# A change to a kernel

A Trainium2 kernel in raw Bass. Each change is traced through the code before it is run; then its result is given, and at the end why.

## The inputs

The reference program's inputs, by name, type and shape:

~~~text
x: float32 [3125, 32]
src: int32 [100000]
dst: int32 [100000]
edge_attr_4: float32 [100000, 4]
edge_weight: float32 [100000]
L2_gnn_conv_w: float32 [3, 8, 32, 32]
L2_gnn_conv_b: float32 [3, 8, 32]
L2_gnn_wc: float32 [3, 3, 32]
L2_gnn_bg: float32 [3, 4, 32]
L3_gnn_W1: float32 [64, 64]
L3_gnn_b1: float32 [64]
L3_gnn_W2: float32 [64, 128]
L3_gnn_b2: float32 [128]
L3_gnn_W3: float32 [128, 64]
L3_gnn_b3: float32 [64]
L3_gnn_W4: float32 [64, 32]
L3_gnn_b4: float32 [32]
~~~

## The kernel

This version passes the check below. Parts that the changes do not touch are left out, as marked.

~~~python
from contextlib import ExitStack, contextmanager
import concourse.bass as bass
from concourse import mybir
F32, I32, U32, BF16 = mybir.dt.float32, mybir.dt.int32, mybir.dt.uint32, mybir.dt.bfloat16
I16, U8 = mybir.dt.int16, mybir.dt.uint8
ALU, ACT, AX = mybir.AluOpType, mybir.ActivationFunctionType, mybir.AxisListType
N, E, D = 3125, 100000, 32
P = 128
HI = -(-N // P)
NPAD = HI * P
RUN = -(-(N + E) // P)
DMA_TILES, HOT_TILES = 21, 16
CT = DMA_TILES + HOT_TILES
SETS = (DMA_TILES, DMA_TILES, DMA_TILES - HOT_TILES)
CHUNKS = -(-(RUN + 1) // CT)
COLS = CHUNKS * CT
HOT = HOT_TILES * P
BANK = 512
HOT_BANKS = HOT // BANK
RING, ACT_RING = 8, 3
# ... lines 21 to 26 stand in the diff
ID_BITS = 17
ID_MASK = (1 << ID_BITS) - 1
KEY_BIAS = 64
# ... lines 30 to 33 left out
DST_BLOCKS = 5
DST_GROUPS = HI // DST_BLOCKS
DST_NODES = DST_BLOCKS * P
BUCKETS = DST_GROUPS * HI
FILLS = BUCKETS + 3 * DST_GROUPS
TILE, QUADS, STEPS1 = BANK, 4, 58
SUBS = TILE // P
TILES = QUADS * STEPS1
SLOTS = TILES * TILE
PER = SLOTS // P
SUBTILES, STEP_SUBS = TILES * SUBS, QUADS * SUBS
CHUNK = QUADS * TILE
FILLER = BUCKETS * P + KEY_BIAS
TABLE_BLOCKS = HI
BLOCK_BITS, BLOCK_BYTES = 5, 4 * D * 2
GROUP_BIT = SUBS * BLOCK_BITS
assert HI % DST_BLOCKS == 0 and E + BUCKETS * (P - 1) + DST_GROUPS * (TILE - P) <= SLOTS
assert EF + FILLS <= SORT and FILLER < 16256
def expected_step(i):
    first, last = (b * (E // BUCKETS + P // 2) // TILE for b in (i, i + 1))
# ... lines 54 to 69 left out
def program(nc, x, src, dst, edge_weight, conv_w, conv_b, wc, bg, W1, b1, W2, b2, W3, b3, W4, b4, out):
# ... lines 71 to 90 left out
    hot_index_dram = nc.dram_tensor("hot_index_dram", [len(SETS), CHUNKS * HOT_TILES, P], I16, kind="Internal").ap()
# ... lines 92 to 105 left out
    def chain(engine, sem):
        count = [0]
        def link(instruction):
            count[0] += 1
            instruction.then_inc(sem, 1)
            engine.wait_ge(sem, count[0])
        return link
    with ctx:
        def sb(name, shape, dt=F32, stack=ctx):
            return stack.enter_context(nc.sbuf_tensor(name, shape, dt))
        dst_col = sb("dst_col", [P, SUBTILES])
        w_col = sb("w_col", [P, SUBTILES])
# ... lines 118 to 120 left out
        end_row = [None, sb("end_row1", [P, HI], U32)]
        fix_row = [None, sb("fix_row1", [P, 1], U32)]
        whole = [None, sb("whole1", [D, P])]
        best_row = sb("best_row", [P, BUCKETS], U32)
        bucket_steps = sb("bucket_steps", [1, BUCKETS], I32)
# ... lines 126 to 131 stand in the diff
        ends = sb("ends", [P, HI, D])
        spare = sb("spare", [P, HI, D])
        parts = sb("parts", [P, TABLE_BLOCKS, 4, D], BF16)
        stat = sb("stat", [P, 4, HI])
        node_f = sb("node_f", [P, HI])
        minus_node = sb("minus_node", [P, HI])
        identity = sb("identity", [P, P])
        sum_parts = sb("sum_parts", [SPLIT, D], BF16)
        minus_parts = sb("minus_parts", [SPLIT, D], BF16)
        def split_rows(link, of, cols=slice(0, HI)):
            left, of = spare[:, cols, :], of[:, cols, :]
# ... lines 143 to 147 left out
        with ExitStack() as own:
# ... lines 149 to 154 left out
            with phase("loaded", "iota_done", "padded", "vec", "keyed", "x_cleared", "stored") as (
# ... lines 156 to 170 left out
                def _(pool):
# ... lines 172 to 174 left out
                    pool.affine_select(out=identity[:, :], in_=identity[:, :], compare_op=ALU.not_equal, fill=1.0,
                                       base=0, pattern=[[-1, P]], channel_multiplier=1).then_inc(padded, 1)
# ... lines 177 to 240 left out
        with ExitStack() as own:
# ... lines 242 to 245 left out
            turned = own.enter_context(nc.psum_tensor("turned", [P, SORT], F32))
            load_t = own.enter_context(nc.psum_tensor("load_t", [P, SORT], F32))
# ... lines 248 to 276 left out
            def sort_tensor(pe, turn_ready, turned_done, copied, swapped=None, load_turned=None, load_moved=None):
                for n in range(turns):
                    pe.wait_ge(turn_ready, n + 1)
                    if n:
                        pe.wait_ge(copied, n)
                    turn_blocks(turned, ping[0]).then_inc(turned_done, 1)
                    if swapped:
                        pe.wait_ge(swapped, STAGES_BEFORE[n])
                        if n:
                            pe.wait_ge(load_moved, n)
                        turn_blocks(load_t, load[STAGES_BEFORE[n] % 2]).then_inc(load_turned, 1)
# ... lines 288 to 369 left out
            key_rows = sb("key_rows", [STEPS1, QUADS, TILE], I32, own)
            weight_rows = sb("weight_rows", [STEPS1, QUADS, TILE], F32, own)
# ... lines 372 to 384 left out
            count0 = sb("count0", [P, BUCKETS], F32, own)
            fill = sb("fill", [P, BUCKETS], F32, own)
            fill_int = sb("fill_int", [P, BUCKETS], I32, own)
            filled = sb("filled", [P, BUCKETS], F32, own)
            base = sb("base", [P, BUCKETS + 1], F32, own)
# ... lines 390 to 406 left out
            tmp = sb("tmp", [P, COLS], F32, own)
            hot_cols = sb("hot_cols", [P, 1, HOTS], F32, own)
            hot_rows = sb("hot_rows", [P, 1, len(HOT_PARTS), P], I16, own)
            ends_in = [sb(f"ends_in{o}", [P, EF], I32, own) for o in range(2)]
            low = sb("low", [P, EF], I32, own)
            high = sb("high", [P, EF], I32, own)
            low16 = sb("low16", [P, EF], BF16, own)
            high16 = sb("high16", [P, EF], BF16, own)
            EB = 20
# ... lines 416 to 435 stand in the diff
            hist = own.enter_context(nc.psum_tensor("hist", [P, BANK], F32))
            sums = own.enter_context(nc.psum_tensor("sums", [P, BANK], F32))
            full_t = own.enter_context(nc.psum_tensor("full_t", [P, BANK], F32))
            out_of_order = [of[:, :].bitcast(I32) for of in (hist, full_t)]
            hot_t = [own.enter_context(nc.psum_tensor(f"hot_t{i}", [P, BANK], F32)) for i in range(1)]
# ... lines 441 to 459 stand in the diff
                    sp.dma_start(ends_in[1][0:EP, :], dst.rearrange("(p f) -> p f", p=EP)).then_inc(ends_loaded, 16)
                    sp.dma_start(w_in[0:EP, :], edge_weight.rearrange("(p f) -> p f", p=EP)).then_inc(ends_loaded, 16)
# ... lines 462 to 466 left out
                    sp.dma_start(keys_dram[0, :, EF:EF + FILLS], fill_shifted[:, :]).then_inc(fills_out, 16)
# ... lines 468 to 470 left out
                    sp.wait_ge(swapped, len(STAGE_BITS))
# ... lines 472 to 483 left out
                    for q in range(QUADS - 1):
                        at = (q + 1) * STEPS1 * TILE - 1
# ... lines 486 to 505 left out
                def _(pool):
                    pool.iota(ramp[:, :], [[1, P]], base=0, channel_multiplier=0,
                              allow_small_or_imprecise_dtypes=True).then_inc(const_done, 1)
                    pool.iota(node_f[:, :], [[P, HI]], base=0, channel_multiplier=1,
                              allow_small_or_imprecise_dtypes=True).then_inc(const_done, 1)
                    pool.iota(slot_ramp[:, :], [[1, COLS]], base=0, channel_multiplier=0,
                              allow_small_or_imprecise_dtypes=True).then_inc(const_done, 1)
                    pool.iota(part_f[:, :], [[0, 1]], base=0, channel_multiplier=1,
                              allow_small_or_imprecise_dtypes=True).then_inc(const_done, 1)
                    pool.memset(ones[:, :], 1.0).then_inc(const_done, 1)
                    pool.iota(bucket_key[:, :], [[P, BUCKETS]], base=P - 1 + KEY_BIAS - FILLER, channel_multiplier=0,
                              allow_small_or_imprecise_dtypes=True).then_inc(const_done, 1)
                    pool.iota(part_c[:, :], [[P, 3]], base=P, channel_multiplier=1,
                              allow_small_or_imprecise_dtypes=True).then_inc(const_done, 1)
                    pool.wait_ge(const_done, 7)
                    pool.affine_select(out=upto[:, :], in_=ones[:, :], compare_op=ALU.is_ge, fill=0.0,
                                       base=0, pattern=[[1, P]], channel_multiplier=-1).then_inc(const_done, 1)
# ... lines 523 to 564 stand in the diff
                    sort_scalar_loaded(act, turned_done0, copied0, load_ready, swapped, kept, load_turned, load_moved)
                    def move_columns(to, of, moved):
                        for half in range(2):
                            of_half = to.rearrange("p (k h i) -> p h i k", h=2, i=STEP_SUBS // 2)[:, half, :, :]
                            act.activation(of_half, of[:, half * BANK:half * BANK + STEP_SUBS // 2 * STEPS1].rearrange("p (i k) -> p i k", k=STEPS1),
                                           ACT.Copy).then_inc(moved, 1)
                    act.wait_ge(key_rows_turned, 1)
                    move_columns(col_key[:, :].bitcast(F32), turned, key_cols_moved)
                    act.wait_ge(load_cols_turned, 1)
                    move_columns(w_col[:, :], load_t, load_cols_moved)
# ... lines 575 to 582 stand in the diff
                    V = nc.vector
                    V.memset(slot_key[1][:, RUN + 1:COLS], 0)
                    V.memset(before_key[:, :], 0)
                    V.memset(zero_rows[:, :], 0.0).then_inc(cleared, 1)
                    def slots_by_dst():
# ... lines 588 to 602 left out
                        link(V.tensor_scalar(f1[:, :], part_f[:, :], float(COLS), None, ALU.mult))
                        link(V.tensor_tensor(fix_row[1][:, :], f1[:, :], first[:, :], ALU.add))
                        link(V.tensor_copy(tmp[:, D:2 * D], full[:, 0:1].broadcast_to([P, D])))
# ... lines 606 to 629 stand in the diff
                        link(V.tensor_copy(count0[:, :], hist[:, 0:BUCKETS]))
                        V.drain().then_inc(count_ready, 1)
                        dve.wait_ge(sums_done, 1)
# ... lines 633 to 639 left out
                        for of in (fill, filled):
                            last = by_group(of[:, :])[:, :, HI - 1]
# ... lines 642 to 647 left out
                        for c in range(3):
                            at = fill_key[:, BUCKETS + c * DST_GROUPS:BUCKETS + (c + 1) * DST_GROUPS]
# ... lines 650 to 697 left out
                    def slots_by_group():
# ... lines 699 to 734 left out
                        V.drain().then_inc(root_rows_ready, 1)
                    dve.wait_ge(const_done, 8)
# ... lines 737 to 743 left out
                    for g in range(2, DST_GROUPS):
                        link(V.scalar_tensor_tensor(high16[0:EP, :], ends_in[1][0:EP, :], float(g * DST_NODES), high16[0:EP, :], ALU.is_ge, ALU.add))
                    link(V.scalar_tensor_tensor(high16[0:EP, :], high16[0:EP, :], float(HI), high[0:EP, :], ALU.mult, ALU.add))
# ... lines 747 to 795 stand in the diff
        gathered = staged = own_row = value = result = None
        def chunk_buffers(stack, n):
# ... lines 798 to 809 left out
        def layer_norm(dve, link, norm_ready, norm_root, count, to, of):
            V = nc.vector
            mean, var = stat[:, 0, :], stat[:, 1, :]
            link(V.tensor_reduce(mean, of, AX.X, ALU.add))
            link(V.tensor_scalar(mean, mean, 1.0 / D, None, ALU.mult))
            link(V.tensor_tensor(to, of, mean.unsqueeze(2).broadcast_to([P, HI, D]), ALU.subtract))
            link(V.tensor_tensor(spare[:, :, :], to, to, ALU.mult))
            link(V.tensor_reduce(var, spare[:, :, :], AX.X, ALU.add))
            link(V.tensor_scalar(var, var, 1.0 / D, EPS, ALU.mult, ALU.add))
            V.drain().then_inc(norm_ready, 1)
            dve.wait_ge(norm_root, count)
            link(V.reciprocal(stat[:, 3, :], stat[:, 2, :]))
            link(V.tensor_tensor(to, to, stat[:, 3, :].unsqueeze(2).broadcast_to([P, HI, D]), ALU.mult))
# ... lines 823 to 825 left out
        def gather_chunk(pool, o, k, chunk_in, used, share):
            if k >= 2:
                pool.wait_ge(used, k - 1)
            for t in dma_columns(k, share):
                at = k * CT + t
# ... lines 831 to 907 left out
        BEFORE, REST = BANK - P, DST_GROUPS * BANK
        with ExitStack() as own:
# ... lines 910 to 913 left out
            dst_kept = [sb(f"dst_kept{i}", [P, len(KEPT_SUBS), DST_NODES], BF16, own) for i in range(3)]
            def one_hot_of(n):
                c, i = divmod(n, STEP_SUBS)
# ... lines 917 to 939 stand in the diff
                        if k < STEPS1:
                            if k >= 2:
                                sp.wait_ge(source_ready, k - 1)
                            sp.dma_start(index_rows[k % 2][:, :], step_row(step_src_dram, k)).then_inc(src_in[k % 2], 16)
                        if k % 8 == 4 and k // 8 < QUADS:
                            q = k // 8
                            of_quad = slot_inside_dram[q * STEPS1 * TILE:(q + 1) * STEPS1 * TILE]
                            sp.dma_start(joined[q * D:(q + 1) * D, :, :].rearrange("p k s -> p (k s)"), of_quad.partition_broadcast(D)).then_inc(joined_in, 16)
# ... lines 948 to 960 left out
                def _(pe):
# ... lines 962 to 969 left out
                    def sources_of(m):
                        number = numbers[m]
                        return [table[:, bass.ds(((number // (1 << (j * BLOCK_BITS))) % (1 << BLOCK_BITS) * BLOCK_BYTES).with_bounds(
                            min_val=0, max_val=(HI - 1) * BLOCK_BYTES, guaranteed_mod_val=0, out_of_modulus=BLOCK_BYTES), SPLIT * 2)].bitcast(BF16)
# ... lines 974 to 984 stand in the diff
                            h = i * DST_BLOCKS + r if i < DST_GROUPS else (r + 1) * DST_BLOCKS - 1
                            at = BEFORE - r * P
                            nc.tensor.matmul(bank(i), own_rows(h), identity16[:, at:at + BANK], start=(r == 0), stop=False)
# ... lines 988 to 990 left out
                    for k in range(STEPS1 + 1):
                        c = k - 1
                        for q in range(QUADS):
                            m = k * QUADS + q
                            t = m - QUADS
                            if m < TILES:
# ... lines 997 to 1000 left out
                                for j in range(SUBS):
                                    i = q * SUBS + j
                                    last = nc.tensor.matmul(rows_found[:, j * SPLIT:(j + 1) * SPLIT], source[k % 3][:, i * P:(i + 1) * P], sources[j],
                                                            start=True, stop=True)
# ... lines 1005 to 1010 stand in the diff
                                    i = q * SUBS + j
                                    n = c * STEP_SUBS + i
                                    pe.wait_ge(hot_ready, n + 1)
                                    nc.tensor.matmul(to[0], found[c % 2][:, i, :], one_hot_of(n)[:, 0:BANK], start=False, stop=False)
                                    nc.tensor.matmul(to[1], found[c % 2][:, i, :], one_hot_of(n)[:, BANK:DST_NODES], start=False, stop=False).then_inc(added, 1)
# ... lines 1016 to 1025 left out
                                        pe.lower_ap(a)
                    for i in range(DST_GROUPS + 2):
                        nc.tensor.matmul(bank(i), own_rows(0), identity16[:, BANK:2 * BANK], start=False, stop=True).then_inc(closed, 1)
# ... lines 1029 to 1037 stand in the diff
                        k, q = divmod(m, QUADS)
# ... lines 1039 to 1051 stand in the diff
                    link = chain(dve, vec)
                    V = nc.vector
# ... lines 1054 to 1060 stand in the diff
                            dve.wait_ge(src_in[k % 2], 16 * (k // 2 + 1))
                            if k >= 3:
                                dve.wait_ge(made_out[k % 3], 16 * (k // 3))
                                dve.wait_ge(tile_found, (k - 2) * QUADS)
                            V.tensor_scalar(source[k % 3][:, :], index_rows[k % 2][:, :], node_f[:, 0:1], None, ALU.is_equal).then_inc(source_ready, 1)
                        c = k - 1
                        for n in range(c * STEP_SUBS, (c + 1) * STEP_SUBS) if c >= 0 else ():
                            i = n - c * STEP_SUBS
                            if i == KEPT_SUBS[0] and c >= 3:
                                dve.wait_ge(kept_out[c % 3], 16 * (c // 3))
                                dve.wait_ge(added, (c - 2) * STEP_SUBS)
                            r = c * len(MADE_SUBS) + MADE_SUBS.index(i) - HOTS1 if i in MADE_SUBS else -1
                            if r >= 0:
                                c_was, was = divmod(r, len(MADE_SUBS))
                                dve.wait_ge(added, c_was * STEP_SUBS + MADE_SUBS[was] + 1)
# ... lines 1076 to 1084 stand in the diff
        with ExitStack() as own:
            index_rows = [sb(f"dst_rows{i}", [P, 2, CHUNK], I16, own) for i in range(2)]
            source = [sb(f"source{i}", [P, 2, CHUNK], BF16, own) for i in range(2)]
            factor = [sb(f"factor{i}", [P, TILE], F32, own) for i in range(3)]
# ... lines 1089 to 1091 left out
            best = [sb(f"best{i}", [P, TILE], F32, own) for i in range(2)]
            best_out = [sb(f"best_out{i}", [P, TILE], F32, own) for i in range(3)]
# ... lines 1094 to 1099 stand in the diff
            GROUP = HI // GROUPS
            AHEAD = 2
# ... lines 1102 to 1111 left out
            def load_factor(sp, k, factor_in):
                sp.dma_start(factor[k % 3][:, :], step_weight_dram[k].unsqueeze(1).broadcast_to([QUADS, D, TILE])).then_inc(factor_in[k % 3], 16)
# ... lines 1114 to 1117 left out
            with phase("index_in0", "index_in1", "source_in0", "source_in1", "factor_in0", "factor_in1", "hot_ready",
# ... lines 1119 to 1134 left out
                def _(dve):
                    link = chain(dve, vec)
# ... lines 1137 to 1142 stand in the diff
                            make_hot(k, b, hot_ready)
            with nc.Fori(0, 10, hint_back_edge=True):
                with phase("vec", "index_in0", "index_in1", "source_in0", "source_in1", "factor_in0", "factor_in1", "factor_in2",
                           "hot_ready", "tile_done", "tile_moved", "sum_done", "risen_ready", "best_ready", "turned_ready",
# ... lines 1147 to 1152 left out
                    ends_in = (ends_in0, ends_in1, ends_in2, ends_in3, ends_in4)
# ... lines 1154 to 1338 left out
        GW = len(GATES) * D
        with ExitStack() as own:
            BEFORE = BANK - P
# ... lines 1342 to 1378 left out
            rows_found = own.enter_context(nc.psum_tensor("rows_found", [P, BANK], F32))
            REST = DST_GROUPS * BANK
            with nc.Fori(0, 3, hint_back_edge=True) as layer:
                with phase("vec", "weights_in", "bias_ready", "source_in0", "source_in1", "source_in2", "tile_found", "tile_moved", "found_used",
                           "weighed_ready", "part_ready", "message_ready", "hot_ready", "added", "closed", "flat_ready", "gates_done", "act_done", "out_ready", "out_done", "kept_in0", "kept_in1", "kept_in2") as (
                        block, vec, weights_in, bias_ready, source_in0, source_in1, source_in2, tile_found, tile_moved, found_used,
                        weighed_ready, part_ready, message_ready, hot_ready, added, closed, flat_ready, gates_done, act_done, out_ready, out_done, kept_in0, kept_in1, kept_in2):
# ... lines 1386 to 1609 left out
        NS = len(STEPS)
        with ExitStack() as own:
# ... lines 1612 to 1631 left out
            acc = own.enter_context(nc.psum_tensor("acc3", [P, BANK], F32))
            ps0 = own.enter_context(nc.psum_tensor("ps0", [P, BANK], F32))
            ps1 = own.enter_context(nc.psum_tensor("ps1", [P, BANK], F32))
            ps2 = [own.enter_context(nc.psum_tensor(f"ps2_{i}", [P, BANK], F32)) for i in range(2)]
            ps3 = own.enter_context(nc.psum_tensor("ps3", [P, BANK], F32))
            ps4 = [own.enter_context(nc.psum_tensor(f"ps4_{i}", [P, BANK // D, D], F32)) for i in range(2)]
# ... lines 1638 to 1885 left out
~~~

## The check

Each version is built for the chip and then run in the instruction-level simulator with its race detector on. The run must end, and the outputs must be finite and agree with the reference within bounds. A version can fail by a data race, a semaphore race, a deadlock, NaN or inf, wrong values, a read of memory that it has not written, or a refusal by the build. The simulator fills memory that was never written with NaN and refuses most reads of bytes that still belong to an earlier tile.

## Change 1, to the kernel above

~~~diff
--- before.py
+++ after.py
@@ -21,6 +21,7 @@
 ACT_BLOCKS = (8, 16, 24)
 DVE_BLOCKS = tuple(b for b in range(HI) if b not in ACT_BLOCKS)
 SPLIT = 3 * D
+MARKED, OUT = SPLIT + 4, D + 4
 EP, EF = 125, 800
 SORT = 1024
 LOG_F, LOG_N = 10, 17
@@ -126,6 +127,7 @@
         tile_info = sb("tile_info", [1, TILES], I32)
         crossing = sb("crossing", [P, QUADS - 1, HI])
         degree = sb("degree", [P, HI])
+        degree_sums = sb("degree_sums", [P, 2 * HI])
         inv_root = sb("inv_root", [P, HI])
         state = sb("state", [P, HI, D])
         rows = sb("rows", [P, HI, D])
@@ -416,20 +418,12 @@
             one_low = sb("one_low", [P, 2, EB, P], BF16, own)
             one_high = sb("one_high", [P, 2, EB, BUCKETS], BF16, own)
             w_in = sb("w_in_order", [P, EF], F32, own)
-            w_parts = sb("w_parts", [P, 3, EF], BF16, own)
             ramp = sb("ramp", [P, P], F32, own)
             ramp16 = sb("ramp16", [P, P], BF16, own)
             slot_ramp = sb("slot_ramp", [P, COLS], F32, own)
             part_f = sb("part_f", [P, 1], F32, own)
             upto = sb("upto", [P, P], F32, own)
             ones = sb("ones", [P, P], F32, own)
-            count = sb("count", [P, HI], F32, own)
-            total = sb("total", [P, HI], F32, own)
-            cum = sb("cum", [P, HI + 1], F32, own)
-            last_at = sb("last_at", [P, HI], F32, own)
-            t0 = sb("t0", [P, HI], F32, own)
-            t1 = sb("t1", [P, HI], F32, own)
-            run = sb("run", [P, HI], I32, own)
             first = sb("first", [P, 1], F32, own)
             full = sb("full", [P, 1], F32, own)
             f1 = sb("f1", [P, 1], F32, own)
@@ -441,19 +435,16 @@
             with phase("sort_in0", "turn_ready0", "turned_done0", "copied0", "keys_out0", "sort_in1", "turn_ready1", "turned_done1", "copied1", "keys_out1",
                        "keys_in0", "keys_in1", "key_rows_in", "key_rows_turned", "key_cols_moved", "ends_loaded", "const_done", "vec", "cleared", "zeros_out",
                        "hot_ready", "hot_used", "count_ready", "sums_done", "full_ready", "full_turned",
-                       "cols_ready", "cols_turned", "index_ready", "index_out", "root_ready", "root_done",
+                       "cols_ready", "cols_turned", "index_ready", "index_out",
                        "filled_ready", "fills_out", "slots_ready", "slots_out", "load_ready", "swapped", "kept", "load_turned", "load_moved", "loads_out", "load_rows_in",
                        "load_cols_turned", "load_cols_moved", "dst_ready", "positive", "rooted", "root_rows_ready", "rows_out") as (
                     block, sort_in0, turn_ready0, turned_done0, copied0, keys_out0, sort_in1, turn_ready1, turned_done1, copied1, keys_out1,
                     keys_in0, keys_in1, key_rows_in, key_rows_turned, key_cols_moved, ends_loaded, const_done, vec, cleared, zeros_out,
                     hot_ready, hot_used, count_ready, sums_done, full_ready, full_turned,
-                    cols_ready, cols_turned, index_ready, index_out, root_ready, root_done,
+                    cols_ready, cols_turned, index_ready, index_out,
                     filled_ready, fills_out, slots_ready, slots_out, load_ready, swapped, kept, load_turned, load_moved, loads_out, load_rows_in,
                     load_cols_turned, load_cols_moved, dst_ready, positive, rooted, root_rows_ready, rows_out):
                 steps = EF // EB
-                def buckets_of(o, n):
-                    cols = BUCKETS if not o else 4 * HI
-                    return one_high[0:EP, n % 2, :, 0:cols]
                 @block.sync
                 def _(sp):
                     sp.dma_start(ends_in[0][0:EP, :], src.rearrange("(p f) -> p f", p=EP)).then_inc(ends_loaded, 16)
@@ -523,42 +514,33 @@
                 @block.tensor
                 def _(pe):
                     pe.wait_ge(const_done, 8)
-                    for o in range(2):
-                        if o:
-                            pe.wait_ge(full_ready, 1)
-                            nc.tensor.transpose(full_t[0:D, P:2 * P], tmp[:, D:2 * D], identity[:, :]).then_inc(full_turned, 1)
-                        cols = (BUCKETS, HI)[o]
-                        for s in range(steps):
-                            n = o * steps + s
-                            pe.wait_ge(hot_ready, n + 1)
-                            if o and not s:
-                                pe.wait_ge(count_ready, 1)
-                            columns = buckets_of(o, n)
-                            for f in range(EB):
-                                last = nc.tensor.matmul(hist[:, 0:(BUCKETS, 4 * HI)[o]], one_low[0:EP, n % 2, f, :], columns[:, f, :],
-                                                        start=(s == 0 and f == 0), stop=(s == steps - 1 and f == EB - 1))
-                            last.then_inc(hot_used, 1)
-                        pe.wait_ge(count_ready, o + 1)
-                        counts = (count0, count)[o]
-                        nc.tensor.matmul(sums[:, 0:cols], upto[:, :], counts[:, :], start=True, stop=True)
-                        nc.tensor.matmul(sums[:, cols:2 * cols], ones[:, :], counts[:, :], start=True, stop=True).then_inc(sums_done, 1)
-                        if not o:
-                            sort_tensor(pe, turn_ready0, turned_done0, copied0, swapped, load_turned, load_moved)
-                            def turn_rows(to, of):
-                                for i in range(STEP_SUBS):
-                                    half, at = divmod(i, STEP_SUBS // 2)
-                                    q, j = divmod(i, SUBS)
-                                    last = nc.tensor.transpose(to[:, half * BANK + at * STEPS1:half * BANK + (at + 1) * STEPS1],
-                                                               of[:, q, j * P:(j + 1) * P].bitcast(F32), identity[0:STEPS1, 0:STEPS1])
-                                return last
-                            pe.wait_ge(key_rows_in, 16 * QUADS)
-                            pe.wait_ge(copied0, turns)
-                            turn_rows(turned, key_rows).then_inc(key_rows_turned, 1)
-                            pe.wait_ge(load_rows_in, 16 * QUADS)
-                            pe.wait_ge(load_moved, turns)
-                            turn_rows(load_t, weight_rows).then_inc(load_cols_turned, 1)
-                            pe.wait_ge(key_cols_moved, 2)
-                            sort_tensor(pe, turn_ready1, turned_done1, copied1)
+                    for n in range(steps):
+                        pe.wait_ge(hot_ready, n + 1)
+                        for f in range(EB):
+                            last = nc.tensor.matmul(hist[:, 0:BUCKETS], one_low[0:EP, n % 2, f, :], one_high[0:EP, n % 2, f, :],
+                                                    start=(n == 0 and f == 0), stop=(n == steps - 1 and f == EB - 1))
+                        last.then_inc(hot_used, 1)
+                    pe.wait_ge(count_ready, 1)
+                    nc.tensor.matmul(sums[:, 0:BUCKETS], upto[:, :], count0[:, :], start=True, stop=True)
+                    nc.tensor.matmul(sums[:, BUCKETS:2 * BUCKETS], ones[:, :], count0[:, :], start=True, stop=True).then_inc(sums_done, 1)
+                    sort_tensor(pe, turn_ready0, turned_done0, copied0, swapped, load_turned, load_moved)
+                    def turn_rows(to, of):
+                        for i in range(STEP_SUBS):
+                            half, at = divmod(i, STEP_SUBS // 2)
+                            q, j = divmod(i, SUBS)
+                            last = nc.tensor.transpose(to[:, half * BANK + at * STEPS1:half * BANK + (at + 1) * STEPS1],
+                                                       of[:, q, j * P:(j + 1) * P].bitcast(F32), identity[0:STEPS1, 0:STEPS1])
+                        return last
+                    pe.wait_ge(key_rows_in, 16 * QUADS)
+                    pe.wait_ge(copied0, turns)
+                    turn_rows(turned, key_rows).then_inc(key_rows_turned, 1)
+                    pe.wait_ge(load_rows_in, 16 * QUADS)
+                    pe.wait_ge(load_moved, turns)
+                    turn_rows(load_t, weight_rows).then_inc(load_cols_turned, 1)
+                    pe.wait_ge(key_cols_moved, 2)
+                    sort_tensor(pe, turn_ready1, turned_done1, copied1)
+                    pe.wait_ge(full_ready, 1)
+                    nc.tensor.transpose(full_t[0:D, P:2 * P], tmp[:, D:2 * D], identity[:, :]).then_inc(full_turned, 1)
                     turn_hot_index(pe, 1, hot_cols, hot_t, cols_ready, cols_turned)
                 @block.scalar
                 def _(act):
@@ -575,8 +557,6 @@
                     act.wait_ge(positive, 1)
                     act.activation(root_rows[:, :, :], root_rows[:, :, :], ACT.Sqrt).then_inc(rooted, 1)
                     sort_scalar(act, turned_done1, copied1)
-                    act.wait_ge(root_ready, 1)
-                    act.activation(stat[:, 2, :], stat[:, 1, :], ACT.Sqrt).then_inc(root_done, 1)
                 @block.vector
                 def _(dve):
                     link = chain(dve, vec)
@@ -606,24 +586,17 @@
                         V.drain().then_inc(full_ready, 1)
                         dve.wait_ge(full_turned, 1)
                         link(V.tensor_copy(whole[1][:, :], full_t[0:D, P:2 * P]))
-                    def histogram(o):
-                        for s in range(steps):
-                            n = o * steps + s
+                    def histogram():
+                        for n in range(steps):
                             if n >= 2:
                                 dve.wait_ge(hot_used, n - 1)
-                            part = slice(s * EB, (s + 1) * EB)
-                            cols = (BUCKETS, HI)[o]
+                            part = slice(n * EB, (n + 1) * EB)
                             V.tensor_tensor(one_low[0:EP, n % 2, :, :], low16[0:EP, part].unsqueeze(2).broadcast_to([EP, EB, P]),
                                             ramp16[0:EP, :].unsqueeze(1).broadcast_to([EP, EB, P]), ALU.is_equal)
-                            columns = buckets_of(o, n)
-                            link(V.tensor_tensor(columns[:, :, 0:cols], high16[0:EP, part].unsqueeze(2).broadcast_to([EP, EB, cols]),
-                                                 ramp16[0:EP, 0:cols].unsqueeze(1).broadcast_to([EP, EB, cols]), ALU.is_equal))
-                            if o:
-                                for i in range(3):
-                                    link(V.tensor_tensor(columns[:, :, (1 + i) * HI:(2 + i) * HI], columns[:, :, 0:HI],
-                                                         w_parts[0:EP, i, part].unsqueeze(2).broadcast_to([EP, EB, HI]), ALU.mult))
+                            link(V.tensor_tensor(one_high[0:EP, n % 2, :, :], high16[0:EP, part].unsqueeze(2).broadcast_to([EP, EB, BUCKETS]),
+                                                 ramp16[0:EP, 0:BUCKETS].unsqueeze(1).broadcast_to([EP, EB, BUCKETS]), ALU.is_equal))
                             V.drain().then_inc(hot_ready, 1)
-                        dve.wait_ge(hot_used, (o + 1) * steps)
+                        dve.wait_ge(hot_used, steps)
                     def by_group(of):
                         return of.rearrange("p (g h) -> p g h", g=DST_GROUPS)
                     def fill_buckets():
@@ -747,49 +720,13 @@
                     link(V.memset(load[0][:, :], 0.0))
                     link(V.tensor_copy(load[0][0:EP, 0:EF], w_in[0:EP, :]))
                     V.drain().then_inc(load_ready, 1)
-                    histogram(0)
+                    histogram()
                     fill_buckets()
                     sort_vector(dve, link, sort_in0, turn_ready0, copied0, swapped, kept)
                     slots_by_group()
                     sort_vector(dve, link, sort_in1, turn_ready1, copied1)
                     dve.wait_ge(keys_in1, 16)
                     slots_by_dst()
-                    for i in range(3):
-                        link(V.tensor_copy(w_parts[0:EP, i, :], w_in[0:EP, :]))
-                        link(V.tensor_tensor(w_in[0:EP, :], w_in[0:EP, :], w_parts[0:EP, i, :], ALU.subtract))
-                    link(V.tensor_scalar(low[0:EP, :], ends_in[1][0:EP, :], P - 1, None, ALU.bitwise_and))
-                    link(V.tensor_scalar(high[0:EP, :], ends_in[1][0:EP, :], 7, None, ALU.logical_shift_right))
-                    V.tensor_copy(low16[0:EP, :], low[0:EP, :])
-                    link(V.tensor_copy(high16[0:EP, :], high[0:EP, :]))
-                    histogram(1)
-                    link(V.tensor_copy(count[:, :], hist[:, 0:HI]))
-                    V.drain().then_inc(count_ready, 1)
-                    link(V.tensor_copy(degree[:, :], count[:, :]))
-                    link(V.tensor_reduce(stat[:, 0, :], hist[:, HI:4 * HI].rearrange("p (a h) -> p h a", a=3), AX.X, ALU.add))
-                    link(V.tensor_scalar(stat[:, 0, :], stat[:, 0, :], 1.0, None, ALU.add))
-                    link(V.tensor_scalar(stat[:, 1, :], stat[:, 0, :], 1e-30, None, ALU.max))
-                    V.drain().then_inc(root_ready, 1)
-                    dve.wait_ge(root_done, 1)
-                    link(V.reciprocal(stat[:, 3, :], stat[:, 2, :]))
-                    link(V.tensor_scalar(stat[:, 0, :], stat[:, 0, :], 0.0, None, ALU.is_gt))
-                    link(V.tensor_tensor(inv_root[:, :], stat[:, 3, :], stat[:, 0, :], ALU.mult))
-                    dve.wait_ge(sums_done, 2)
-                    link(V.tensor_copy(total[:, :], sums[:, HI:2 * HI]))
-                    link(V.memset(cum[:, 0:1], 0.0))
-                    link(V.memset(t0[:, :], 1.0))
-                    link(V.tensor_tensor_scan(cum[:, 1:HI + 1], t0[:, :], total[:, :], 0.0, ALU.mult, ALU.add))
-                    link(V.tensor_tensor(last_at[:, :], sums[:, 0:HI], cum[:, 0:HI], ALU.add))
-                    link(V.tensor_tensor(last_at[:, :], last_at[:, :], node_f[:, :], ALU.add))
-                    link(V.tensor_scalar(last_at[:, :], last_at[:, :], float(P * RUN - 1), None, ALU.min))
-                    link(V.tensor_scalar(run[:, :], last_at[:, :], 1.0 / RUN, None, ALU.mult))
-                    link(V.tensor_scalar(t0[:, :], run[:, :], -float(RUN), None, ALU.mult))
-                    link(V.tensor_tensor(t0[:, :], t0[:, :], last_at[:, :], ALU.add))
-                    link(V.tensor_scalar(t1[:, :], t0[:, :], 0.0, None, ALU.is_lt))
-                    link(V.tensor_scalar(t0[:, :], t0[:, :], float(RUN), None, ALU.is_ge))
-                    link(V.tensor_tensor(t0[:, :], t0[:, :], t1[:, :], ALU.subtract))
-                    link(V.tensor_tensor(t0[:, :], t0[:, :], run[:, :], ALU.add))
-                    link(V.tensor_scalar(t0[:, :], t0[:, :], float(COLS - RUN), 1.0, ALU.mult, ALU.add))
-                    link(V.tensor_tensor(end_row[1][:, :], t0[:, :], last_at[:, :], ALU.add))
                     read_sources(dve, link, 1, (1,), own_node, tmp, hot_cols, hot_rows, hot_t, cols_ready, cols_turned, index_ready)
         marks = ExitStack()
         joined = sb("joined", [P, STEPS1, TILE], U8, marks)
@@ -917,23 +854,36 @@
                 if i in KEPT_SUBS:
                     return dst_kept[c % 3][:, KEPT_SUBS.index(i), :]
                 return dst_hot[(c * len(MADE_SUBS) + MADE_SUBS.index(i)) % HOTS1][:, :]
-            found = [sb(f"found_first{i}", [P, STEP_SUBS, SPLIT], BF16, own) for i in range(2)]
+            found = [sb(f"found_first{i}", [P, STEP_SUBS, MARKED], BF16, own) for i in range(2)]
             identity16 = sb("identity16_first", [P, 2 * BANK], BF16, own)
-            flat_first = sb("flat_first", [SPLIT, NPAD], F32, own)
-            sum_f = sb("sum_f", [SPLIT, D], F32, own)
+            marks_col = sb("marks_col", [P, SUBTILES, 4], BF16, own)
+            w_left = sb("w_left", [P, SUBTILES], F32, own)
+            flat_first = sb("flat_first", [MARKED, NPAD], F32, own)
+            sum_f = sb("sum_f", [MARKED, OUT], F32, own)
+            upto_first = sb("upto_first", [P, P], F32, own)
+            ones_first = sb("ones_first", [P, P], F32, own)
             sums = own.enter_context(nc.psum_tensor("sums_first", [P, 7 * BANK], F32))
             rows_found = own.enter_context(nc.psum_tensor("rows_found_first", [P, BANK], F32))
             with phase("vec", "norm_ready", "norm_root", "const_done", "ident_ready", "src_in0", "src_in1", "source_ready",
                        "made_out0", "made_out1", "made_out2", "tile_found", "tile_moved", "hot_ready", "added", "closed", "flat_ready", "rest_ready",
-                       "rows_done", "rows_moved", "joined_in", "kept_out0", "kept_out1", "kept_out2") as (
+                       "parted", "marks_ready", "marked", "rows_done", "rows_moved", "root_ready", "root_done", "degree_ready", "degree_summed", "joined_in", "kept_out0", "kept_out1", "kept_out2") as (
                     block, vec, norm_ready, norm_root, const_done, ident_ready, src_in0, src_in1, source_ready,
                     made_out0, made_out1, made_out2, tile_found, tile_moved, hot_ready, added, closed, flat_ready, rest_ready,
-                    rows_done, rows_moved, joined_in, kept_out0, kept_out1, kept_out2):
+                    parted, marks_ready, marked, rows_done, rows_moved, root_ready, root_done, degree_ready, degree_summed, joined_in, kept_out0, kept_out1, kept_out2):
                 kept_out = (kept_out0, kept_out1, kept_out2)
                 src_in, made_out = (src_in0, src_in1), (made_out0, made_out1, made_out2)
                 @block.gpsimd
                 def _(pool):
                     pool.iota(node_row[:, :], [[1, DST_NODES]], base=0, channel_multiplier=0).then_inc(const_done, 1)
+                    pool.memset(ones_first[:, :], 1.0).then_inc(const_done, 1)
+                    pool.wait_ge(const_done, 2)
+                    pool.affine_select(out=upto_first[:, :], in_=ones_first[:, :], compare_op=ALU.is_ge, fill=0.0,
+                                       base=0, pattern=[[1, P]], channel_multiplier=-1).then_inc(const_done, 1)
+                    pool.wait_ge(marks_ready, 1)
+                    for k in range(STEPS1):
+                        if k >= 2:
+                            pool.wait_ge(added, (k - 1) * STEP_SUBS)
+                        pool.tensor_copy(found[k % 2][:, :, SPLIT:MARKED], marks_col[:, k * STEP_SUBS:(k + 1) * STEP_SUBS, :]).then_inc(marked, 1)
                 @block.sync
                 def _(sp):
                     for k in range(STEPS1 + 2):
@@ -974,11 +924,11 @@
                             for j in range(SUBS)]
                     def sums_of(m):
                         group = (numbers.pop(m) // (1 << GROUP_BIT)).with_bounds(min_val=0, max_val=DST_GROUPS - 1)
-                        return (sums[0:SPLIT, bass.ds(group * BANK, BANK)], sums[0:SPLIT, REST:REST + DST_GROUPS * P][:, bass.ds(group * P, P)])
+                        return (sums[0:MARKED, bass.ds(group * BANK, BANK)], sums[0:MARKED, REST:REST + DST_GROUPS * P][:, bass.ds(group * P, P)])
                     def own_rows(h):
-                        return parts[:, h, 0:3, :].rearrange("p s c -> p (s c)")
+                        return parts[:, h, :, :].rearrange("p s c -> p (s c)")
                     def bank(i):
-                        return sums[0:SPLIT, i * BANK:(i + 1) * BANK]
+                        return sums[:, i * BANK:(i + 1) * BANK]
                     pe.wait_ge(ident_ready, 1)
                     for i in range(DST_GROUPS + 1):
                         for r in range(BANK // P):
@@ -1005,6 +955,8 @@
                                 last.then_inc(tile_found, 1)
                             if t >= 0:
                                 pe.wait_ge(tile_moved, t + 1)
+                                if not q:
+                                    pe.wait_ge(marked, c + 1)
                             to, to_next = to_next, None
                             for j in range(SUBS):
                                 if t >= 0:
@@ -1029,9 +981,13 @@
                     pe.wait_ge(flat_ready, 1)
                     pe.wait_ge(rest_ready, 1)
                     for h in range(HI):
-                        b, at = divmod(h, BANK // D)
-                        last = nc.tensor.matmul(sums[:, b * BANK + at * D:b * BANK + (at + 1) * D], flat_first[:, h * P:(h + 1) * P], sum_f[:, :], start=True, stop=True)
+                        b, at = divmod(h, BANK // OUT)
+                        last = nc.tensor.matmul(sums[:, b * BANK + at * OUT:b * BANK + (at + 1) * OUT], flat_first[:, h * P:(h + 1) * P], sum_f[:, :], start=True, stop=True)
                     last.then_inc(rows_done, 1)
+                    pe.wait_ge(const_done, 3)
+                    pe.wait_ge(degree_ready, 1)
+                    nc.tensor.matmul(sums[:, 2 * BANK:2 * BANK + HI], upto_first[:, :], degree[:, :], start=True, stop=True)
+                    nc.tensor.matmul(sums[:, 2 * BANK + HI:2 * BANK + 2 * HI], ones_first[:, :], degree[:, :], start=True, stop=True).then_inc(degree_summed, 1)
                 @block.scalar
                 def _(act):
                     for m in range(TILES):
@@ -1039,13 +995,17 @@
                         if not q and k >= 2:
                             act.wait_ge(added, (k - 1) * STEP_SUBS)
                         act.wait_ge(tile_found, m + 1)
-                        act.activation(found[k % 2][:, q * SUBS:(q + 1) * SUBS, :], rows_found[:, 0:SUBS * SPLIT].rearrange("p (i c) -> p i c", c=SPLIT),
+                        act.activation(found[k % 2][:, q * SUBS:(q + 1) * SUBS, 0:SPLIT], rows_found[:, 0:SUBS * SPLIT].rearrange("p (i c) -> p i c", c=SPLIT),
                                        ACT.Copy).then_inc(tile_moved, 1)
                     act.wait_ge(closed, DST_GROUPS + 2)
                     of_rest = flat_first[:, :].rearrange("c (g n) -> c g n", g=DST_GROUPS)[:, :, BANK:DST_NODES]
-                    act.activation(of_rest, sums[0:SPLIT, REST:REST + DST_GROUPS * P].rearrange("c (g n) -> c g n", g=DST_GROUPS), ACT.Copy).then_inc(rest_ready, 1)
+                    act.activation(of_rest, sums[0:MARKED, REST:REST + DST_GROUPS * P].rearrange("c (g n) -> c g n", g=DST_GROUPS), ACT.Copy).then_inc(rest_ready, 1)
                     act.wait_ge(rows_done, 1)
-                    act.activation(ends[:, :, :].rearrange("p h c -> p (h c)"), sums[:, 0:HI * D], ACT.Copy).then_inc(rows_moved, 1)
+                    for b in range(2):
+                        h, n = b * (BANK // OUT), min(BANK // OUT, HI - b * (BANK // OUT))
+                        act.activation(ends[:, h:h + n, :], sums[:, b * BANK:b * BANK + n * OUT].rearrange("p (h c) -> p h c", c=OUT)[:, :, 0:D], ACT.Copy).then_inc(rows_moved, 1)
+                    act.wait_ge(root_ready, 1)
+                    act.activation(inv_root[:, :], inv_root[:, :], ACT.Sqrt).then_inc(root_done, 1)
                     root(act, norm_ready, norm_root, 1)
                 @block.vector
                 def _(dve):
@@ -1054,7 +1014,15 @@
                     link(V.memset(identity16[:, :], 0.0))
                     link(V.tensor_copy(identity16[:, BEFORE:BANK], identity[:, :]))
                     V.drain().then_inc(ident_ready, 1)
-                    link(V.tensor_copy(sum_f[:, :], sum_parts[:, :]))
+                    link(V.memset(sum_f[:, :], 0.0))
+                    V.tensor_copy(sum_f[0:SPLIT, 0:D], sum_parts[:, :])
+                    link(V.tensor_copy(sum_f[SPLIT:MARKED, D:OUT], identity[SPLIT:MARKED, SPLIT:MARKED]))
+                    V.memset(marks_col[:, :, 0], 1.0)
+                    link(V.tensor_copy(marks_col[:, :, 1], w_col[:, :]))
+                    link(V.tensor_tensor(w_left[:, :], w_col[:, :], marks_col[:, :, 1], ALU.subtract))
+                    link(V.tensor_copy(marks_col[:, :, 2], w_left[:, :]))
+                    link(V.tensor_tensor(marks_col[:, :, 3], w_left[:, :], marks_col[:, :, 2], ALU.subtract))
+                    V.drain().then_inc(marks_ready, 1)
                     dve.wait_ge(const_done, 1)
                     for k in range(STEPS1 + 1):
                         if k < STEPS1:
@@ -1076,9 +1044,25 @@
                             V.tensor_scalar(one_hot_of(n), node_row[:, :], dst_col[:, n:n + 1], None, ALU.is_equal).then_inc(hot_ready, 1)
                     dve.wait_ge(closed, DST_GROUPS + 2)
                     for g in range(DST_GROUPS):
-                        V.tensor_copy(flat_first[:, g * DST_NODES:g * DST_NODES + BANK], sums[0:SPLIT, g * BANK:(g + 1) * BANK])
+                        V.tensor_copy(flat_first[:, g * DST_NODES:g * DST_NODES + BANK], sums[0:MARKED, g * BANK:(g + 1) * BANK])
                     V.drain().then_inc(flat_ready, 1)
-                    dve.wait_ge(rows_moved, 1)
+                    dve.wait_ge(rows_done, 1)
+                    for b in range(2):
+                        h, n = b * (BANK // OUT), min(BANK // OUT, HI - b * (BANK // OUT))
+                        of_nodes = sums[:, b * BANK:b * BANK + n * OUT].rearrange("p (h c) -> p h c", c=OUT)
+                        V.tensor_copy(degree[:, h:h + n], of_nodes[:, :, D])
+                        link(V.tensor_reduce(stat[:, 0, h:h + n], of_nodes[:, :, D + 1:OUT], AX.X, ALU.add))
+                    V.drain().then_inc(degree_ready, 1)
+                    link(V.tensor_scalar(stat[:, 0, :], stat[:, 0, :], 1.0, None, ALU.add))
+                    link(V.tensor_scalar(inv_root[:, :], stat[:, 0, :], 1e-30, None, ALU.max))
+                    V.drain().then_inc(root_ready, 1)
+                    link(V.tensor_scalar(stat[:, 0, :], stat[:, 0, :], 0.0, None, ALU.is_gt))
+                    dve.wait_ge(root_done, 1)
+                    link(V.reciprocal(inv_root[:, :], inv_root[:, :]))
+                    link(V.tensor_tensor(inv_root[:, :], inv_root[:, :], stat[:, 0, :], ALU.mult))
+                    dve.wait_ge(degree_summed, 1)
+                    link(V.tensor_copy(degree_sums[:, :], sums[:, 2 * BANK:2 * BANK + 2 * HI]))
+                    dve.wait_ge(rows_moved, 2)
                     layer_norm(dve, link, norm_ready, norm_root, 1, state[:, :, :], ends[:, :, :])
                     link(V.tensor_copy(rows[:, :, :], state[:, :, :]))
                     split_rows(link, rows[:, :, :])
@@ -1094,6 +1078,11 @@
             group_best = sb("group_best", [P, DST_GROUPS, HI, D], F32, own)
             cross_best = sb("cross_best", [P, HI, D], F32, own)
             pick = sb("pick", [P, QUADS - 1, P], F32, own)
+            cum = sb("cum", [P, HI + 1], F32, own)
+            last_at = sb("last_at", [P, HI], F32, own)
+            run = sb("run", [P, HI], I32, own)
+            t0 = sb("t0", [P, HI], F32, own)
+            t1 = sb("t1", [P, HI], F32, own)
             acc = [own.enter_context(nc.psum_tensor(f"acc1_{i}", [P, 2 * TILE], F32)) for i in range(3)]
             rise = [own.enter_context(nc.psum_tensor(f"rise{i}", [P, TILE], F32)) for i in range(2)]
             GROUPS = 5
@@ -1137,6 +1126,22 @@
                     dve.wait_ge(lane_ready, 1)
                     for q in range(QUADS - 2, -1, -1):
                         link(nc.vector.tensor_scalar(pick[:, q, :], pick[:, 0, :], float(q * D + D - 1), None, ALU.is_equal))
+                    V = nc.vector
+                    link(V.memset(cum[:, 0:1], 0.0))
+                    link(V.memset(t0[:, :], 1.0))
+                    link(V.tensor_tensor_scan(cum[:, 1:HI + 1], t0[:, :], degree_sums[:, HI:2 * HI], 0.0, ALU.mult, ALU.add))
+                    link(V.tensor_tensor(last_at[:, :], degree_sums[:, 0:HI], cum[:, 0:HI], ALU.add))
+                    link(V.tensor_tensor(last_at[:, :], last_at[:, :], node_f[:, :], ALU.add))
+                    link(V.tensor_scalar(last_at[:, :], last_at[:, :], float(P * RUN - 1), None, ALU.min))
+                    link(V.tensor_scalar(run[:, :], last_at[:, :], 1.0 / RUN, None, ALU.mult))
+                    link(V.tensor_scalar(t0[:, :], run[:, :], -float(RUN), None, ALU.mult))
+                    link(V.tensor_tensor(t0[:, :], t0[:, :], last_at[:, :], ALU.add))
+                    link(V.tensor_scalar(t1[:, :], t0[:, :], 0.0, None, ALU.is_lt))
+                    link(V.tensor_scalar(t0[:, :], t0[:, :], float(RUN), None, ALU.is_ge))
+                    link(V.tensor_tensor(t0[:, :], t0[:, :], t1[:, :], ALU.subtract))
+                    link(V.tensor_tensor(t0[:, :], t0[:, :], run[:, :], ALU.add))
+                    link(V.tensor_scalar(t0[:, :], t0[:, :], float(COLS - RUN), 1.0, ALU.mult, ALU.add))
+                    link(V.tensor_tensor(end_row[1][:, :], t0[:, :], last_at[:, :], ALU.add))
                     dve.wait_ge(index_in[PAIRS1 % 2], 16)
                     for k in range(STEPS1, STEPS1 + AHEAD):
                         for b in range(DST_BLOCKS):
~~~

### Trace

1. The diff in order.
   - Constants: `MARKED` = 100, `OUT` = 36.
   - New persistent tile `degree_sums` [128, 50].
   - Sort phase: `w_parts`, `count`, `cum` and similar tiles, the second histogram, and `root_ready`/`root_done` go. PE keeps one histogram, the sorts and the `full_t` transpose.
   - First-sum phase: `found` widens to 100 columns. `marks_col`, `w_left`, `upto_first`, `ones_first` and six semaphores are added. `own_rows` and `bank` widen to 128.
   - Output: 36-column groups in banks 0 and 1, and degree prefixes in bank 2. ACT and DVE read banks 0 and 1.
   - Next phase: `cum`, `last_at`, `run`, `t0`, `t1` and the `end_row[1]` computation arrive.

2. Sort phase. DVE posts `hot_ready` once per step, 800/20 = 40 times, and PE waits for 1 to 40. DVE step n waits `hot_used` >= n-1, so step 2 waits for 1 and step 39 for 38. The tail waits 40. `count_ready` reaches 1, and `sums_done` reaches 1. Both second-round waits left with their increments. `full_ready` is posted in `slots_by_dst`, after the second sort. PE reaches its wait after that sort too, so the transpose order holds. No cycle appears.

3. Do removed producers leave readers behind? `degree`, `inv_root` and `end_row[1]` were written here. `degree` and `inv_root` are now written in the first-sum phase, and `end_row[1]` in the one after. `slots_by_dst` writes `fix_row[1]` from `first` and `f1`, not from these. The printed lines between contain no read of them.

4. Marks. DVE writes plane 0 with `V.memset(marks_col[:, :, 0], 1.0)`. Planes 1 to 3 hold the bf16 split of `w_col`. Each dependent subtraction follows a `link`, and `V.drain().then_inc(marks_ready, 1)` covers the unlinked memset. `w_col` was filled by ACT in the sort phase. Tiles have 232*4 = 928 columns, and step 57 slices 912:928, which is in range.

5. Pool ring. For k = 0 and 1 there is no wait. At k = 2 Pool waits `added` >= 16, when all 16 pairs reading `found[0]` for c = 0 are done. At k = 57 it waits 896, covering c = 55, the last user of `found[1]`. PE waits `marked` >= c+1 at q = 0, and `tile_moved` per tile. ACT writes columns 0:96 and Pool writes 96:100, so they are disjoint. The ring closes.

6. `const_done`. The iota posts 1 and the memset 2, then `affine_select` posts 3 after a wait for 2. Could DVE's wait for 1 be met by the memset? The Trainium skill's GPSIMD Engine Reference says each core starts an instruction only after its share of the previous one, and completion needs all eight cores. The memset therefore cannot complete before the iota. PE's wait for 3 covers both fp32 matrices.

7. PSUM widths. `bank(i)` covers 128 partitions, and `own_rows(h)` flattens 4*32 = 128 columns. Later sums have M = 100 onto partitions 0:100. The start matmuls have already set the bits of all four quadrants, so accumulation is defined. Partitions 96:100 initially receive `parts[:, h, 3, 0:4]`, so that plane must hold zero. Its writer is in left-out lines and remains undecided. The same holds for whether filler slots have an out-of-range `dst_col`; a filler with a valid destination would count 1 in `degree`.

8. Output projection. BANK//OUT = 14. Nodes h = 0..13 occupy 504 columns of bank 0. Nodes h = 14..24 occupy 396 columns of bank 1. `sum_f` is zeroed and linked. Its rows 0:96 receive `sum_parts`, and rows 96:100, columns 32:36, receive the identity block. Start partition 96 is a quadrant boundary. `flat_ready` follows a drain after these, so PE reads written data. Both operands contract over 100 partitions.

9. Readers after `rows_done`. ACT executes `act.wait_ge(rows_done, 1)`, then copies `sums[:, b * BANK:b * BANK + n * OUT]` for b = 0, 1. DVE executes `dve.wait_ge(rows_done, 1)`, then copies `of_nodes[:, :, D]` and reduces `of_nodes[:, :, D + 1:OUT]` from the same banks. Does anything order them? `rows_moved` is awaited by DVE only after all of its reads. ACT's first later wait is `root_ready`, after its copies. Both engines can therefore enter bank 0 on all 128 partitions when the last projection completes. ACT's b = 0 read covers 14*32 = 448 elements per partition, long enough to overlap DVE's first 14-element copy. Before the change DVE waited for `rows_moved`, and only ACT read these banks.

10. Do different columns or read-only access close that? The Trainium skill's PSUM page says ScalarE-read with VectorE-read on one bank and quadrant collides even at disjoint columns, and returns wrong reader data. Neither closes it. Whether the detector models this read pair is the remaining uncertainty.

11. Degree tail. `degree_ready` follows a drain over both banks' copies. PE writes bank 2 columns 0:50, whose earlier DVE reader finished before `flat_ready`. DVE reads after `degree_summed`. `inv_root` passes DVE, ACT, DVE through `root_ready` and `root_done`. `rows_moved` reaches 2 before `layer_norm` reads `ends`. These orders hold.

12. Moved prefix arithmetic. `cum`, `t0`, `t1` and `run` are each written before reading, under linked instructions. `degree_sums[:, HI:2 * HI]` holds the totals and 0:25 the within-block prefix, matching the former formula. The new first-phase tiles add roughly 12.5 KiB per partition. The total cannot be formed because the hot-tile counts are left out.

13. Ranking. The counters and projections close. Step 9 is the one visible ordering gap, and it is met as soon as `rows_done` fires. The fourth `parts` plane and the fillers depend on lines left out. The forecast is an ACT/DVE bank conflict, with material doubt because both accesses are reads.

Verdict before the run: it fails with a data race (chance of passing: 52 in 100).

### Result

The version failed with a data race.

~~~text
PsumBankConflict: PSUM bank conflict (core 0): Activation READ(sums_first) and the earlier DVE READ(sums_first) both use PSUM bank 0, partitions 0-31, and nothing orders them: the earlier instruction is DVE instruction #2401 and engine Activation is only synchronized with DVE instructions through #2399.
Prior Instruction I-22295 : DVE TensorReduce out=[dt.float32@stat_set:[[100, 128], [1, 14]]] in=[dt.float32@sums_first_set+33:[[3584, 128], [36, 14], [1, 3]]] op=AluOpType.add axis=AxisListType.X  update:S[vec]++1
Current Instruction I-20537 : ACT Activation wait:S[rows_done]>=1 out=[dt.float32@ends_set:[[800, 128], [1, 448]]] in=[dt.float32@sums_first_set:[[3584, 128], [36, 14], [1, 32]], 0, 1, 0] func=ActivationFunctionType.Copy  update:S[rows_moved]++1
~~~

## Trying a fix

Step 9 found this fault: DVE instruction #2401 is its b = 0 `tensor_reduce` at column 33, and the Activation READ is the 448-element b = 0 copy. Awaiting `rows_moved` >= 2 before DVE's loop orders both banks, b = 1 included.

~~~diff
--- before.py
+++ after.py
@@ -1048,4 +1048,5 @@
                     V.drain().then_inc(flat_ready, 1)
                     dve.wait_ge(rows_done, 1)
+                    dve.wait_ge(rows_moved, 2)
                     for b in range(2):
                         h, n = b * (BANK // OUT), min(BANK // OUT, HI - b * (BANK // OUT))
@@ -1063,5 +1064,4 @@
                     dve.wait_ge(degree_summed, 1)
                     link(V.tensor_copy(degree_sums[:, :], sums[:, 2 * BANK:2 * BANK + 2 * HI]))
-                    dve.wait_ge(rows_moved, 2)
                     layer_norm(dve, link, norm_ready, norm_root, 1, state[:, :, :], ends[:, :, :])
                     link(V.tensor_copy(rows[:, :, :], state[:, :, :]))
~~~

ACT posts `rows_moved` twice after `rows_done` alone, before it waits for `root_ready`, so the earlier DVE wait closes no cycle. PE writes only bank 2 afterwards, behind `degree_ready`. No tile or count changes, and `ends` stays covered. The doubt is a hidden fault: the fourth `parts` plane and filler slots rest on left-out lines, and the moved `end_row[1]` arithmetic has not been reached. Chance of passing: 82 in 100.

The patched version passed the check.

The run confirms that awaiting both ACT copies before DVE's loop orders the readers; the patched version was not run on a chip. It cures the fault and keeps the change. It gives up DVE reading bank 0 while ACT reads bank 1: a wait for `rows_moved` >= b + 1 inside the loop would allow that, untested here. The kept `rows_done` wait is redundant, since ACT posts `rows_moved` only after it. The forecast's doubts about filler slots, the fourth `parts` plane and `end_row[1]` did not come true in this check.

## Why change 1 failed

The deciding rule, in the Trainium skill's PSUM page, is that two engines using one bank and quadrant need an order, even when both read. Before the change only ACT read these results, and DVE waited for `rows_moved` before it used `ends`.

A chip would be harmed where the reads overlap: that page measured `PSUM_COLLISION` on 20 of 20 executes for ScalarE-read with VectorE-read, with readers mostly getting wrong data. This kernel was not run on one.

The trace in hindsight. Step 9 decided it and step 10 gave the rule. Step 1's "six semaphores are added" is false: `parted`, `marks_ready`, `marked`, `root_ready`, `root_done`, `degree_ready` and `degree_summed` make seven. Step 12's "roughly 12.5 KiB" is slightly high: 7424 + 3712 + 1024 + 256 + 16 = 12432 bytes, about 12.1 KiB. The first result settles step 10's doubt: the detector does object to two reads. Step 7 left the fourth `parts` plane and the fillers to left-out lines. The patched version keeps those lines and meets the check, so neither broke it there.

To carry over. When a change lets a second engine use a PSUM bank that another engine also uses, check that semaphores order their accesses to each bank and quadrant, two reads included. Waiting on the same producer does not order them, and disjoint columns do not remove the need for an order.
